# A change to a kernel

A Trainium2 kernel in Tile for eight cores. Each change is traced through the code before it is run; then its result is given, and at the end why.

## The inputs

From the reference program:

~~~python
kernel_name = 'mk_prb_d1_jaxref_r4_c99b77'
~~~

The reference program's inputs, by name, type and shape, before any split over the cores:

~~~text
L0_attn_hidden_states: bfloat16 [4, 2048, 256]
L0_attn_Wq: bfloat16 [256, 256]
L0_attn_bq: bfloat16 [256]
L0_attn_Wk: bfloat16 [256, 256]
L0_attn_bk: bfloat16 [256]
L0_attn_Wv: bfloat16 [256, 256]
L0_attn_bv: bfloat16 [256]
L0_attn_Wo: bfloat16 [256, 256]
L0_attn_bo: bfloat16 [256]
L0_ffn_wg: bfloat16 [256, 16]
L0_ffn_bg: bfloat16 [16]
L0_ffn_w1: bfloat16 [16, 256, 64]
L0_ffn_b1: bfloat16 [16, 64]
L0_ffn_w2: bfloat16 [16, 64, 256]
L0_ffn_b2: bfloat16 [16, 256]
L0_ffn_gamma: bfloat16 [256]
L0_ffn_beta: bfloat16 [256]
~~~

## The kernel

This version passes the check below.

~~~python
import numpy as np
import ml_dtypes
import concourse.bass as bass
from concourse import mybir
BF = mybir.dt.bfloat16
F32 = mybir.dt.float32
F32R = mybir.dt.float32r
I32 = mybir.dt.int32
A = mybir.ActivationFunctionType
OP = mybir.AluOpType
AX = mybir.AxisListType
ET = mybir.EngineType
ALPHA = 3.6
L_LO, L_HI = 1e-25, 1e30
QBS = [(0, 512), (512, 256), (768, 256)]
WIDTH = 1536
def input_shard_spec():
    return {"L0_attn_hidden_states": (("core_a", "core_b"), None, None)}
def _table():
    r = np.arange(128)
    ident = np.eye(128)
    blk = (r[:, None] // 32 == r[None, :] // 32)
    cmask = (r[None, :] == 32 * (r[:, None] // 32) + 16)
    g16 = (r[:, None] % 16 == r[None, :] % 16)
    tri = r[:, None] < r[None, :]
    col16 = (r % 32 == 16)[:, None]
    return np.concatenate([ident, blk, cmask, col16, g16, tri], axis=1).astype(ml_dtypes.bfloat16)
def kernel(tc, ins, outs):
    from contextlib import ExitStack
    with ExitStack() as st:
        st.enter_context(tc.manual_schedule(engines={ET.PE, ET.Activation, ET.DVE, ET.Pool}))
        _body(tc, ins, outs, st)
def _body(tc, ins, outs, st):
    from contextlib import ExitStack
    nc = tc.nc
    names = ["hidden_states", "Wq", "bq", "Wk", "bk", "Wv", "bv", "Wo", "bo"]
    x, Wq, bq, Wk, bk, Wv, bv, Wo, bo = [ins["L0_attn_" + n] for n in names]
    wg, bg, w1, b1, w2, b2, gamma, beta = [
        ins["L0_ffn_" + n] for n in ["wg", "bg", "w1", "b1", "w2", "b2", "gamma", "beta"]]
    out = outs[0]
    GROUPS = [list(range(8))]
    V, S, G, P, Y = nc.vector, nc.scalar, nc.gpsimd, nc.tensor, nc.sync
    tab = nc.inline_tensor(_table(), name="const_tab")
    halves = nc.inline_tensor(np.repeat(np.arange(8) % 2, 128).reshape(8, 128, 1).astype(np.float32), name="half_tab")
    cp = st.enter_context(tc.tile_pool(name="const", bufs=1))
    pm = st.enter_context(tc.psum_pool(name="pm", bufs=1, reuse_waits="tile"))
    qtmp = st.enter_context(tc.tile_pool(name="qtmp", bufs=2, reuse_waits="tile"))
    ph = st.enter_context(tc.tile_pool(name="phase", bufs=1, reuse_waits="tile"))
    pre = ExitStack()
    wp = pre.enter_context(tc.tile_pool(name="wp", bufs=1))
    cols = [0]
    def mm(o, l, r, start, stop, **k):
        cols[0] += r.free_size() * r.partition_size() // 128
        P.matmul(o, lhsT=l, rhs=r, start=start, stop=stop, **k)
    def tr(o, i, idn):
        cols[0] += 128
        P.transpose(o, i, idn)
    pid = nc.sync.partition_id()
    half = nc.sync.snap(pid % 2)
    other = nc.sync.snap(1 - half)
    x_sb = cp.tile([128, 2, 8, 256], BF, name="x_sb")
    xs = x_sb[:].rearrange("p o t d -> p (o t) d")
    xv = x.rearrange("b (h p t) d -> (b h) p t d", h=2, p=128)
    def xload(o, t0):
        hv = half if o == 0 else other
        Y.dma_start(out=x_sb[:, o, t0:t0 + 4], in_=xv[bass.ds(hv, 1)][:, :, t0:t0 + 4, :].rearrange("o p t d -> p (o t) d"))
    consts = cp.tile([128, 641], BF, name="consts")
    wn = {nm: wp.tile([128, 2, 256], BF, name="wn_" + nm) for nm in "kqvo"}
    def wload(nm, w, eng):
        eng.dma_start(out=wn[nm][:], in_=w.rearrange("(c p) d -> p c d", p=128))
    w1_bf = wp.tile([128, 2, 16, 64], BF, name="w1_bf")
    S.dma_start(out=consts[:, 0:385], in_=tab[:, 0:385])
    xload(0, 0)
    wload("k", Wk, S)
    wload("q", Wq, S)
    xload(0, 4)
    rows = wp.tile([1, 512], BF, name="rows")
    Y.dma_start(out=rows[:, 0:256], in_=bq.rearrange("(o n) -> o n", o=1))
    wload("v", Wv, Y)
    b1_row = wp.tile([1, 1024], BF, name="b1_row")
    for c in range(2):
        Y.dma_start(out=w1_bf[:, c], in_=w1[:, c * 128:(c + 1) * 128, :].rearrange("e p f -> p e f"))
    xload(1, 0)
    xload(1, 4)
    Y.dma_start(out=b1_row[:], in_=b1.rearrange("(o e) f -> o (e f)", o=1))
    wload("o", Wo, Y)
    Y.dma_start(out=consts[:, 385:641], in_=tab[:, 385:641])
    h_sb = cp.tile([128, 1], F32, name="h_sb")
    Y.dma_start(out=h_sb[:], in_=halves[bass.ds(pid, 1)].rearrange("o p k -> p (o k)"))
    wg_sb = cp.tile([128, 2, 16], BF, name="wg_sb")
    Y.dma_start(out=wg_sb[:], in_=wg.rearrange("(c p) e -> p c e", p=128))
    bv_row = cp.tile([1, 256], BF, name="bv_row")
    Y.dma_start(out=bv_row[:], in_=bv.rearrange("(o n) -> o n", o=1))
    def bcast(ap1d, n, name):
        t = cp.tile([128, n], BF, name=name)
        Y.dma_start(out=t[:], in_=ap1d[:].partition_broadcast(128))
        return t
    bg_b = bcast(bg, 16, "bg_b")
    w2_sb = cp.tile([128, 8, 256], BF, name="w2_sb")
    Y.dma_start(out=w2_sb[:], in_=w2.rearrange("(c two) f d -> (two f) c d", two=2))
    b2_sb = cp.tile([16, 256], BF, name="b2_sb")
    Y.dma_start(out=b2_sb[:], in_=b2[:, :])
    bo_b = bcast(bo, 256, "bo_b")
    ga_b = bcast(gamma, 256, "ga_b")
    be_b = bcast(beta, 256, "be_b")
    ident, blk, cmask = consts[:, 0:128], consts[:, 128:256], consts[:, 256:384]
    g16, tri = consts[:, 385:513], consts[:, 513:641]
    WkT = cp.tile([128, 2, 4, 4, 32], F32R, name="WkT", tag="WkT")
    WqT = cp.tile([128, 2, 4, 4, 32], F32R, name="WqT", tag="WqT")
    WvT = cp.tile([128, 2, 256], F32R, name="WvT")
    WoT = cp.tile([128, 2, 256], BF, name="WoT")
    xn = cp.tile([128, 8, 256], F32R, name="xn")
    xnT = cp.tile([128, 2, 2048], F32R, name="xnT", tag="big")
    v_aug = cp.tile([128, 16, 16, 32], BF, name="v_aug")
    k_aug = [cp.tile([128, 2048], F32R, name=f"k_aug{g}") for g in range(4)]
    q_aug = [cp.tile([128, 1024], F32R, name=f"q_aug{g}") for g in range(4)]
    hT = cp.tile([128, 8, 1024], BF, name="hT")
    kap = cp.tile([128, 4], F32, name="kap")
    bd = cp.tile([128, 4, 128], BF, name="bd")
    cb = cp.tile([128, 4], F32, name="cb")
    bq_pad = cp.tile([128, 4], F32, name="bq_pad")
    b1_sb = cp.tile([128, 8], F32, name="b1_sb")
    col16 = cp.tile([128, 1], F32, name="col16")
    identr = cp.tile([128, 128], F32R, name="identr")
    identf = cp.tile([128, 128], F32, name="identf")
    st6 = cp.tile([128, 16, 6], F32, name="st6")
    mv = cp.tile([128, 16, 2], F32, name="mv")
    rstd = cp.tile([128, 16], F32, name="rstd")
    nmr = cp.tile([128, 16], F32, name="nmr")
    eps = cp.tile([128, 1], F32, name="eps")
    mhalf = cp.tile([128, 4], F32, name="mhalf")
    okall = cp.tile([128, 8, 16], F32, name="okall")
    w1_sb = wp.tile([128, 2, 1024], F32R, name="w1_sb")
    sq = wp.tile([128, 2, 2, 512], BF, name="sq")
    onec = wp.tile([128, 1], BF, name="onec")
    def misc(dt=F32, n=512):
        return pm.tile([128, n], dt, name="mi", tag="mi")
    def bank2():
        return pm.tile([128, 512], F32, name="av", tag="av")
    def kproj_mm(g, tch, ps):
        for c in range(2):
            mm(ps, WkT[:, c, g].rearrange("p h i -> p (h i)"), xnT[:, c, tch * 512:(tch + 1) * 512], c == 0, c == 1)
    def kproj_ev(g, tch, ps):
        V.tensor_scalar(k_aug[g][:, tch * 512:(tch + 1) * 512], ps, col16[:, 0:1], None, OP.add)
    def qproj_a(g, qh, ps):
        for c in range(2):
            mm(ps, WqT[:, c, g].rearrange("p h i -> p (h i)"), xnT[:, c, qh * 512:(qh + 1) * 512], c == 0, c == 1)
        qs = qtmp.tile([128, 512], F32, name="qs")
        V.tensor_scalar(qs[:], ps, bq_pad[:, g:g + 1], 0.25, OP.add, OP.mult)
        q2 = qtmp.tile([128, 512], BF, name="q2")
        V.tensor_tensor(q2[:], qs[:], qs[:], OP.mult)
        return qs, q2
    def qproj_b(g, qh, qs, q2, cps):
        mm(cps, bd[:, g, :], q2[:], True, True)
        V.scalar_tensor_tensor(q_aug[g][:, qh * 512:(qh + 1) * 512], cps, cb[:, g:g + 1], qs[:], OP.add, OP.add)
    with tc.psum_pool(name="pp", bufs=3, reuse_waits="tile") as pp:
        def duo(dt=F32):
            return pp.tile([128, 1024 if dt != BF else 2048], dt, name="duo", tag="duo")
        V.memset(eps[:], 1e-5)
        warm = wp.tile([128, 1], F32, name="warm")
        S.activation(warm[:], eps[:], A.Sqrt)
        zero = wp.tile([128, 512], BF, name="zero")
        V.memset(zero[:], 0.0)
        V.memset(WkT[:].bitcast(F32), 0.0)
        V.memset(WqT[:].bitcast(F32), 0.0)
        V.memset(onec[:], 1.0)
        V.memset(mhalf[:], -0.5)
        bqp = wp.tile([1, 4, 4, 32], BF, name="bqp")
        V.memset(bqp[:], 0.0)
        G.memset(v_aug[:, 0:2, :, 16:32], 1.0)
        G.memset(sq[:], 0.0)
        V.tensor_copy(identr[:], ident)
        V.tensor_copy(col16[:], consts[:, 384:385])
        def warmup(n):
            ps = pm.tile([128, 512], F32, name="mi", tag="mi")
            for _ in range(n):
                mm(ps[:], zero[:, 0:128], zero[:], True, True)
        def stats(t0, n):
            for t in range(t0, t0 + n):
                V.bn_stats(st6[:, t, :], xs[:, t, :])
                V.bn_aggr(mv[:, t, :], st6[:, t, :])
        def root_own(t0):
            S.activation(rstd[:, t0:t0 + 4], mv[:, t0:t0 + 4, 1], A.Sqrt, bias=eps[:, 0:1])
        def rn_own(t0):
            r4 = rstd[:, t0:t0 + 4]
            V.reciprocal(r4, r4)
            V.scalar_tensor_tensor(nmr[:, t0:t0 + 4], mv[:, t0:t0 + 4, 0], -1.0, r4, OP.mult, OP.mult)
        def rn_other(t0):
            r4 = rstd[:, t0:t0 + 4]
            G.tensor_scalar(r4, mv[:, t0:t0 + 4, 1], 1e-5, None, OP.add)
            G.tensor_tensor(r4, r4, mhalf[:], OP.pow)
        def norm(eng, dst, t):
            if eng is S:
                S.activation(dst, xs[:, t, :], A.Identity, bias=nmr[:, t:t + 1], scale=rstd[:, t:t + 1])
            else:
                eng.tensor_scalar(dst, xs[:, t, :], mv[:, t, 0:1], rstd[:, t:t + 1], OP.subtract, OP.mult)
        def transp(t0):
            ps = duo(F32R)
            for j in range(4):
                for c in range(2):
                    tr(ps[:, c * 512 + j * 128:c * 512 + (j + 1) * 128], xn[:, t0 + j, c * 128:(c + 1) * 128], identr[:])
            S.copy(xnT[:, 0, t0 * 128:t0 * 128 + 512], ps[:, 0:512])
            V.tensor_copy(xnT[:, 1, t0 * 128:t0 * 128 + 512], ps[:, 512:1024])
        def wtrans(nm):
            ps = duo(BF)
            for dc in range(2):
                for fc in range(2):
                    tr(ps[:, dc * 256 + fc * 128:dc * 256 + (fc + 1) * 128], wn[nm][:, fc, dc * 128:(dc + 1) * 128], ident)
            src = ps[:, 0:512].rearrange("p (c f) -> p c f", c=2)
            if nm in "kq":
                dst = (WkT if nm == "k" else WqT)[:].rearrange("p c g h i -> p c (g h) i")[:, :, :, 0:16]
                S.copy(dst, src.rearrange("p c (h i) -> p c h i", i=16))
            else:
                S.copy((WvT if nm == "v" else WoT)[:], src)
        def expert_in(c8):
            ps = duo()
            for qh in range(2):
                for c in range(2):
                    mm(ps[:, qh * 512:(qh + 1) * 512], w1_sb[:, c, c8 * 128:(c8 + 1) * 128],
                       xnT[:, c, qh * 512:(qh + 1) * 512], c == 0, c == 1)
            S.activation(hT[:, c8, :], ps[:], A.Gelu, bias=b1_sb[:, c8:c8 + 1])
        warmup(4)
        wtrans("k")
        wtrans("q")
        stats(0, 4)
        root_own(0)
        stats(4, 2)
        for i, w in enumerate((WkT, WqT)):
            wv_ = w[:].rearrange("p c g h i -> p c (g h) i")[:, :, :, 0:16]
            G.tensor_tensor(sq[:, i].rearrange("p c (h i) -> p c h i", i=32)[:, :, :, 0:16], wv_, wv_, OP.mult)
        rn_own(0)
        norm(S, xn[:, 0], 0)
        norm(S, xn[:, 1], 1)
        norm(V, xn[:, 2], 2)
        norm(V, xn[:, 3], 3)
        stats(6, 2)
        root_own(4)
        wtrans("v")
        V.tensor_copy(bqp[:, :, :, 0:16], rows[:, 0:256].rearrange("o (g h i) -> o g h i", g=4, h=4))
        kps = bank2()
        for g in range(4):
            mm(kps[:, 16 + g:17 + g], bqp[:, g].rearrange("o h i -> o (h i)"), onec[0:1, :], True, True)
        transp(0)
        rn_own(4)
        norm(S, xn[:, 4], 4)
        norm(S, xn[:, 5], 5)
        norm(V, xn[:, 6], 6)
        norm(V, xn[:, 7], 7)
        for i in range(2):
            for g in range(4):
                for c in range(2):
                    mm(kps[:, i * 4 + g:i * 4 + g + 1], sq[:, i, c, g * 128:(g + 1) * 128], onec[:], c == 0, c == 1)
        for c in range(2):
            G.tensor_copy(w1_sb[:, c], w1_bf[:, c].rearrange("p e f -> p (e f)"))
        t1 = wp.tile([128, 4], F32, name="t1")
        t2 = wp.tile([128, 4], BF, name="t2")
        V.tensor_copy(kap[:], kps[:, 0:4])
        V.tensor_copy(bq_pad[:], kps[:, 16:20])
        V.tensor_tensor(t1[:], bq_pad[:], bq_pad[:], OP.mult)
        V.tensor_tensor(t1[:], t1[:], kps[:, 4:8], OP.add)
        V.scalar_tensor_tensor(t2[:], t1[:], 0.0625, kap[:], OP.mult, OP.mult)
        mps = bank2()
        mm(mps[:, 0:4], blk, t2[:], True, True)
        for c8 in range(8):
            mm(mps[:, 8 + c8:9 + c8], b1_row[:, c8 * 128:(c8 + 1) * 128], onec[0:1, :], True, True)
        mu = wp.tile([128, 4], F32, name="mu")
        V.tensor_scalar(mu[:], mps[:, 0:4], 1e-12, None, OP.max)
        V.tensor_copy(b1_sb[:], mps[:, 8:16])
        S.activation(mu[:], mu[:], A.Sqrt)
        transp(4)
        ps = misc()
        qq = qproj_a(0, 0, ps[:])
        expert_in(0)
        rmu = wp.tile([128, 4], F32, name="rmu")
        V.reciprocal(rmu[:], mu[:])
        V.scalar_tensor_tensor(rmu[:], rmu[:], -0.5 * ALPHA, kap[:], OP.mult, OP.mult)
        V.tensor_scalar(cb[:], mu[:], col16[:, 0:1], -0.5 * ALPHA, OP.mult, OP.mult)
        for g in range(4):
            V.tensor_scalar(bd[:, g, :], cmask, rmu[:, g:g + 1], None, OP.mult)
        ps = bank2()
        kproj_mm(0, 0, ps[:])
        kproj_ev(0, 0, ps[:])
        ps = misc()
        qproj_b(0, 0, *qq, ps[:])
        expert_in(1)
        xo = ph.tile([128, 8, 256], F32R, name="xo", tag="base")
        stats(8, 4)
        rn_other(8)
        expert_in(2)
        ps = bank2()
        for j in range(2):
            for c in range(2):
                mm(ps[:, j * 256:(j + 1) * 256], xnT[:, c, j * 128:(j + 1) * 128], WvT[:, c, :], c == 0, c == 1)
        V.tensor_copy(v_aug[:, 0:2, :, 0:16], ps[:].rearrange("p (t h i) -> p t h i", t=2, i=16))
        expert_in(3)
        stats(12, 4)
        rn_other(12)
        for t in range(2, 16, 2):
            G.memset(v_aug[:, t:t + 2, :, 16:32], 1.0)
        for t in range(8, 12):
            norm(V, xo[:, t - 8], t)
        for c8 in range(4, 8):
            expert_in(c8)
        wtrans("o")
        for t in range(12, 16):
            norm(V, xo[:, t - 8], t)
        V.tensor_copy(identf[:], ident)
        V.scalar_tensor_tensor(nmr[:, 8:16], mv[:, 8:16, 0], -1.0, rstd[:, 8:16], OP.mult, OP.mult)
    pre.close()
    pS = st.enter_context(tc.psum_pool(name="pS", bufs=2, reuse_waits="tile"))
    prb = st.enter_context(tc.tile_pool(name="prb", bufs=3, reuse_waits="tile"))
    osb = st.enter_context(tc.tile_pool(name="osb", bufs=2, reuse_waits="tile"))
    lp = st.enter_context(tc.tile_pool(name="late", bufs=1, reuse_waits="tile"))
    base = ph.tile([128, 8, 256], F32, name="base", tag="base")
    send = lp.tile([128, 8 * 256 + 16], BF, name="send")
    onq = lp.tile([128, 8, 256], BF, name="onq")
    G.memset(onq[:], 0.0)
    maskT = ph.tile([16, 1024], BF, name="maskT")
    def pack(qbs):
        banks = []
        for bi, (q0, w) in enumerate(qbs):
            r = 512 // w
            for g in range(4):
                for k0 in range(0, 16, r):
                    for h in range(4):
                        banks.append([(bi, g, k0 + j, h, j * w, w, q0) for j in range(r)])
        chunks = []
        for i in range(0, len(banks), WIDTH // 512):
            part_ = banks[i:i + WIDTH // 512]
            ch = [(u[:4] + (512 * n + u[4],) + u[5:], u[4]) for n, b_ in enumerate(part_) for u in b_]
            ch.sort(key=lambda e: (e[0][0], e[0][1], e[1]))
            chunks.append(([e[0] for e in ch], 512 * len(part_)))
        return chunks
    def normalise(q0, w, g, o):
        nt, t0 = w // 128, q0 // 128
        ps = misc(F32R)
        for t in range(nt):
            tr(ps[:, t * 128:(t + 1) * 128], o[:, t * 128:(t + 1) * 128], identr[:])
        pv = ps[:, 0:w].rearrange("p (t h i) -> p t h i", t=nt, h=4).bitcast(F32)
        l = osb.tile([128, 4, 4], F32, name="l")
        lv = l[:, 0:nt]
        V.tensor_copy(lv, pv[:, :, :, 16])
        rl = osb.tile([128, 4, 4], F32, name="rl")
        V.reciprocal(rl[:, 0:nt], lv)
        dst = onq[:, t0:t0 + nt, g * 64:(g + 1) * 64].rearrange("p t (h i) -> p t h i", h=4)
        V.tensor_tensor(dst, pv[:, :, :, 0:16], rl[:, 0:nt].unsqueeze(3).to_broadcast([128, nt, 4, 16]), OP.mult)
        ok = okall[:, t0:t0 + nt, 4 * g:4 * g + 4]
        V.tensor_scalar(ok, lv, L_HI, None, OP.is_le)
        V.scalar_tensor_tensor(ok, lv, L_LO, ok, OP.is_ge, OP.mult)
    def attention(qbs, lanes, done):
        chunks = pack(qbs)
        av, left = {}, {}
        hist = []
        urgent = []
        def avs(ch, p):
            for (bi, g, kt, h, c, w, q0) in ch[0]:
                if (bi, g) not in av:
                    av[bi, g] = pm.tile([128, 512], F32, name="av", tag="av")
                mm(av[bi, g][32 * h:32 * h + 32, 0:w], v_aug[:, kt, 4 * g + h, :], p[:, c:c + w],
                   kt == 0, kt == 15, tile_position=(0, 32 * h))
                left[bi, g] = left.get((bi, g), 64) - 1
                if not left[bi, g]:
                    o = osb.tile([128, 512], F32R, name="o")
                    V.tensor_copy(o[:, 0:w], av[bi, g][:, 0:w])
                    urgent.append((bi, g, o))
        def step(i):
            if urgent:
                bi, g, o = urgent.pop(0)
                q0, w = qbs[bi]
                normalise(q0, w, g, o)
                done(bi, g)
                return
            order = (0, 1) if i < 17 or i % 2 else (1, 0)
            for ln in order:
                while lanes[ln]:
                    try:
                        return next(lanes[ln][0])
                    except StopIteration:
                        lanes[ln].pop(0)
        spare = 0
        for i, ch in enumerate(chunks):
            s = pS.tile([128, WIDTH], F32, name="s")
            for n in (min(spare, 512), spare - 512):
                if n > 0:
                    mm(s[:, 0:n], w2_sb[:, 0, 0:128], w2_sb[:, 0:2].rearrange("p c d -> p (c d)")[:, 0:n], True, True)
            for (bi, g, kt, h, c, w, q0) in ch[0]:
                mm(s[:, c:c + w], k_aug[g][32 * h:32 * h + 32, kt * 128:(kt + 1) * 128],
                   q_aug[g][32 * h:32 * h + 32, q0:q0 + w], True, True, tile_position=(32 * h, 0))
            p = prb.tile([128, WIDTH], BF, name="p")
            S.activation(p[:, :ch[1]], s[:, :ch[1]], A.Exp)
            hist.append((ch, p))
            if len(hist) > 2:
                avs(*hist.pop(0))
            c0 = cols[0]
            step(i)
            spare = max(0, 256 - cols[0] + c0)
        while hist:
            avs(*hist.pop(0))
        while urgent or any(lanes):
            step(0)
    def fill_v(t0):
        ps = misc()
        for j in range(2):
            for c in range(2):
                mm(ps[:, j * 256:(j + 1) * 256], xnT[:, c, (t0 + j) * 128:(t0 + j + 1) * 128], WvT[:, c, :], c == 0, c == 1)
        V.tensor_copy(v_aug[:, t0:t0 + 2, :, 0:16], ps[:].rearrange("p (t h i) -> p t h i", t=2, i=16))
    def fill_k(tch):
        ps = misc()
        kproj_mm(0, tch, ps[:])
        kproj_ev(0, tch, ps[:])
    def fill_x(t0, c):
        ps = misc(F32R)
        for j in range(4):
            tr(ps[:, j * 128:(j + 1) * 128], xo[:, t0 - 8 + j, c * 128:(c + 1) * 128], identr[:])
        V.tensor_copy(xnT[:, c, t0 * 128:t0 * 128 + 512], ps[:])
    def rest():
        for f, *a in [(fill_v, 2), (fill_k, 1), (fill_v, 4), (fill_x, 8, 0), (fill_x, 8, 1), (fill_v, 6), (fill_k, 2),
                      (fill_v, 8), (fill_v, 10), (fill_x, 12, 0), (fill_x, 12, 1), (fill_k, 3), (fill_v, 12), (fill_v, 14)]:
            f(*a)
            yield
    def prep_k(g):
        for tch in range(4):
            ps = misc()
            kproj_mm(g, tch, ps[:])
            kproj_ev(g, tch, ps[:])
            yield
    def prep_q(g, qh):
        ps = misc()
        qs, q2 = qproj_a(g, qh, ps[:])
        yield
        ps = misc()
        qproj_b(g, qh, qs, q2, ps[:])
        yield
    state = {}
    def gate():
        xT = ph.tile([128, 2, 2048], BF, name="xT", tag="base")
        for hf in range(2):
            for c in range(2):
                ps = misc(BF, 1024)
                for j in range(8):
                    tr(ps[:, j * 128:(j + 1) * 128], xs[:, hf * 8 + j, c * 128:(c + 1) * 128], ident)
                V.tensor_copy(xT[:, c, hf * 1024:(hf + 1) * 1024], ps[:])
                yield
        lg = lp.tile([128, 16, 16], F32, name="lg")
        ps = misc()
        for t in range(16):
            for c in range(2):
                mm(ps[:, t * 16:(t + 1) * 16], xT[:, c, t * 128:(t + 1) * 128], wg_sb[:, c, :], c == 0, c == 1)
        ones = lp.tile([128, 128], BF, name="ones")
        V.memset(ones[:], 1.0)
        cs = lp.tile([128, 16], F32, name="cs")
        b3 = lambda a: a.unsqueeze(2).to_broadcast([128, 16, 16])
        e3 = lambda a: a.unsqueeze(1).to_broadcast([128, 16, 16])
        V.tensor_tensor(lg[:], ps[:, 0:256].rearrange("p (t e) -> p t e", e=16), b3(rstd[:]), OP.mult)
        yield
        ps = misc()
        for c in range(2):
            mm(ps[:, 0:16], ones[:], wg_sb[:, c, :], c == 0, c == 1)
        V.tensor_copy(cs[:], ps[:, 0:16])
        ex = lp.tile([128, 16, 16], F32, name="ex")
        V.tensor_tensor(ex[:], b3(nmr[:]), e3(cs[:]), OP.mult)
        yield
        V.tensor_tensor(lg[:], lg[:], ex[:], OP.add)
        V.tensor_tensor(lg[:], lg[:], e3(bg_b[:]), OP.add)
        m1 = lp.tile([128, 16], F32, name="m1")
        V.tensor_reduce(m1[:], lg[:], AX.X, OP.max)
        V.tensor_tensor(lg[:], lg[:], b3(m1[:]), OP.subtract)
        yield
        S.activation(ex[:], lg[:], A.Exp)
        yield
        V.tensor_reduce(m1[:], ex[:], AX.X, OP.add)
        V.reciprocal(m1[:], m1[:])
        V.tensor_tensor(ex[:], ex[:], b3(m1[:]), OP.mult)
        yield
        V.tensor_reduce(m1[:], ex[:], AX.X, OP.max)
        V.tensor_tensor(lg[:], ex[:], b3(m1[:]), OP.is_ge)
        yield
        V.scalar_tensor_tensor(lg[:], lg[:], -4.0, ex[:], OP.mult, OP.add)
        V.tensor_reduce(m1[:], lg[:], AX.X, OP.max)
        yield
        V.tensor_scalar(m1[:], m1[:], 0.0, None, OP.max)
        V.tensor_tensor(lg[:], ex[:], b3(m1[:]), OP.is_ge)
        V.tensor_tensor(ex[:], ex[:], lg[:], OP.mult)
        yield
        allm = cp.tile([128, 8, 128], F32, name="allm")
        mine = lp.tile([128, 128], F32, name="mine")
        V.tensor_copy(mine[:], ex[:, 0:8, :].rearrange("p t e -> p (t e)"))
        with tc.collective(replica_groups=GROUPS, shared_outs=[allm[:]], sems=1) as cc:
            inc = cc.remote_dma_broadcast_einops(allm[:], mine[:], remote_sem=cc.sems[0], repeat="R p f -> S p R f")
            cc.wait_inc(cc.sems[0], inc, acquire=[allm[:]])
        state["ex"], state["allm"] = ex, allm
        yield
    def denominators():
        allm, ex = state["allm"], state["ex"]
        dn = lp.tile([128, 2, 128], F32, name="dn")
        for par in range(2):
            V.tensor_tensor(dn[:, par], allm[:, par], allm[:, par + 2], OP.add)
            V.tensor_tensor(dn[:, par], dn[:, par], allm[:, par + 4], OP.add)
            V.tensor_tensor(dn[:, par], dn[:, par], allm[:, par + 6], OP.add)
            yield
        V.tensor_scalar(dn[:], dn[:], 1e-6, None, OP.add)
        V.reciprocal(dn[:, 0], dn[:, 0])
        yield
        V.reciprocal(dn[:, 1], dn[:, 1])
        h1 = lp.tile([128, 1], F32, name="h1")
        V.tensor_scalar(h1[:], h_sb[:], -1.0, 1.0, OP.mult, OP.add)
        yield
        rd = lp.tile([128, 2, 128], F32, name="rd")
        V.tensor_scalar(rd[:, 0], dn[:, 0], h1[:, 0:1], None, OP.mult)
        V.scalar_tensor_tensor(rd[:, 0], dn[:, 1], h_sb[:, 0:1], rd[:, 0], OP.mult, OP.add)
        V.tensor_scalar(rd[:, 1], dn[:, 1], h1[:, 0:1], None, OP.mult)
        V.scalar_tensor_tensor(rd[:, 1], dn[:, 0], h_sb[:, 0:1], rd[:, 1], OP.mult, OP.add)
        exf = ex[:].rearrange("p (o t) e -> p o (t e)", o=2)
        V.scalar_tensor_tensor(rd[:], exf, 4.0, rd[:], OP.mult, OP.mult)
        state["rd"] = rd
        yield
    def select():
        rd = state["rd"]
        RT = lp.tile([128, 256], F32, name="RT")
        ps = misc()
        for o in range(2):
            tr(ps[:, o * 128:(o + 1) * 128], rd[:, o], identf[:])
        V.tensor_copy(RT[:], ps[:, 0:256])
        cand = lp.tile([128, 1], I32, name="cand")
        V.memset(cand[:], 1 << 30)
        cnt = lp.tile([128, 1], BF, name="cnt")
        kb = lp.tile([128, 1], I32, name="kb")
        junk = lp.tile([128, 256], BF, name="junk")
        for bit in range(30, -1, -1):
            V.tensor_scalar(junk[:], RT[:], cand[:].bitcast(F32)[:, 0:1], None, OP.is_ge, OP.add, accum_out=cnt[:])
            yield
            ps = misc()
            mm(ps[:, 0:1], g16, cnt[:], True, True)
            V.tensor_scalar(kb[:], ps[:, 0:1], 1023.5, float(1 << bit), OP.is_lt, OP.mult)
            V.scalar_tensor_tensor(cand[:], cand[:], (1 << bit) >> 1, kb[:], OP.bitwise_or, OP.bitwise_xor)
        T = cand
        Tf = T[:].bitcast(F32)[:, 0:1]
        gtT = lp.tile([128, 256], BF, name="gtT")
        eqT = lp.tile([128, 256], BF, name="eqT")
        cg = lp.tile([128, 1], F32, name="cg")
        ce = lp.tile([128, 1], F32, name="ce")
        V.tensor_scalar(gtT[:], RT[:], Tf, None, OP.is_gt, OP.add, accum_out=cg[:])
        V.tensor_scalar(eqT[:], RT[:], Tf, None, OP.is_equal)
        V.tensor_reduce(ce[:], eqT[:, 128:256], AX.X, OP.add)
        V.tensor_tensor(ce[:], ce[:], h_sb[:], OP.mult)
        yield
        bc = lp.tile([128, 2, 128], BF, name="bc")
        V.tensor_copy(bc[:, 0], cg[:].to_broadcast([128, 128]))
        V.tensor_copy(bc[:, 1], ce[:].to_broadcast([128, 128]))
        ge = lp.tile([128, 2, 8, 16], BF, name="ge")
        ps = misc(BF, 1024)
        tr(ps[:, 0:128], gtT[:, 0:128], ident)
        tr(ps[:, 128:256], eqT[:, 0:128], ident)
        V.tensor_copy(ge[:].rearrange("p a t e -> p (a t e)"), ps[:, 0:256])
        yield
        ps = misc()
        mm(ps[:, 0:16], bc[:, 0], g16[:, 0:16], True, False)
        mm(ps[:, 0:16], bc[:, 1], g16[:, 0:16], False, False)
        for t in range(8):
            mm(ps[:, 0:16], tri, ge[:, 1, t], False, t == 7)
        lim = lp.tile([128, 16], F32, name="lim")
        V.tensor_scalar(lim[:], ps[:, 0:16], -1.0, 1024.0, OP.mult, OP.add)
        cum = lp.tile([128, 8, 16], F32, name="cum")
        V.memset(cum[:, 0], 0.0)
        for t in range(7):
            V.tensor_tensor(cum[:, t + 1], cum[:, t], ge[:, 1, t], OP.add)
            if t == 3:
                yield
        yield
        V.tensor_tensor(cum[:], cum[:], lim[:].unsqueeze(1).to_broadcast([128, 8, 16]), OP.is_lt)
        V.tensor_tensor(cum[:], cum[:], ge[:, 1], OP.mult)
        mk = lp.tile([128, 8, 16], BF, name="mk")
        V.tensor_tensor(mk[:], cum[:], ge[:, 0], OP.add)
        yield
        ps = misc(BF, 1024)
        for t in range(8):
            tr(ps[0:16, t * 128:(t + 1) * 128], mk[:, t, :], ident)
        V.tensor_copy(maskT[:], ps[0:16, :])
        md = nc.dram_tensor("mask_rows", [16, 1024], BF)
        Y.dma_start(out=md[:, :], in_=maskT[:])
        mb = cp.tile([128, 8, 1024], BF, name="mb", tag="big")
        for two in range(2):
            src = md[:, :].rearrange("(c two) t -> two c t", two=2)[two]
            Y.dma_start(out=mb[two * 64:(two + 1) * 64], in_=src.partition_broadcast(64))
        state["mb"] = mb
        yield
    one1 = lp.tile([1, 1], BF, name="one1")
    G.memset(one1[:], 1.0)
    bo2 = lp.tile([128, 256], F32, name="bo2")
    def ffn():
        bvr = lp.tile([128, 2, 128], BF, name="bvr")
        ps = misc()
        for c in range(2):
            mm(ps[:, c:c + 1], bv_row[:, c * 128:(c + 1) * 128], one1[:], True, True)
        for c in range(2):
            V.tensor_copy(bvr[:, c], ps[:, c:c + 1].to_broadcast([128, 128]))
        yield
        ps = misc()
        for c in range(2):
            mm(ps[:, 0:256], bvr[:, c], WoT[:, c, :], c == 0, c == 1)
        V.tensor_tensor(bo2[:], ps[:, 0:256], bo_b[:], OP.add)
        V.tensor_tensor(bo2[:], bo2[:], be_b[:], OP.add)
        xr = [cp.tile([128, 4, 256], F32, name=f"xr{w}", tag=w) for w in ("WkT", "WqT")]
        for t in range(8):
            G.tensor_tensor(xr[t // 4][:, t % 4], xs[:, t, :], bo2[:], OP.add)
        yield
        mb = state["mb"]
        for c8 in range(0, 8, 2):
            V.tensor_tensor(hT[:, c8:c8 + 2], hT[:, c8:c8 + 2], mb[:, c8:c8 + 2], OP.mult)
            yield
        mv2 = lp.tile([128, 8, 2], F32, name="mv2")
        for t in range(8):
            ps = misc()
            for c8 in range(8):
                if c8 == 4:
                    yield
                mm(ps[:, 0:256], hT[:, c8, t * 128:(t + 1) * 128], w2_sb[:, c8, :], c8 == 0, False)
            mm(ps[:, 0:256], maskT[:, t * 128:(t + 1) * 128], b2_sb[:], False, True)
            V.tensor_tensor(base[:, t], ps[:, 0:256], xn[:, t, :], OP.add)
            s6 = osb.tile([128, 6], F32, name="s6")
            V.bn_stats(s6[:], base[:, t])
            V.bn_aggr(mv2[:, t], s6[:])
            yield
        ve = lp.tile([128, 8], F32, name="ve")
        V.tensor_scalar(ve[:], mv2[:, :, 1], 1e-5, None, OP.add)
        yi = lp.tile([128, 8], I32, name="yi")
        V.tensor_scalar(yi[:], ve[:].bitcast(I32), 1, None, OP.logical_shift_right)
        V.tensor_scalar(yi[:], yi[:], -1.0, float(0x5f3759df), OP.mult, OP.add)
        y = yi[:].bitcast(F32)
        tt = lp.tile([128, 8], F32, name="tt")
        yield
        for n in range(4):
            V.tensor_tensor(tt[:], y, y, OP.mult)
            V.tensor_tensor(tt[:], tt[:], ve[:], OP.mult)
            V.tensor_scalar(tt[:], tt[:], -0.5, 1.5, OP.mult, OP.add)
            V.tensor_tensor(y, y, tt[:], OP.mult)
            if n % 2:
                yield
        for t in range(8):
            V.scalar_tensor_tensor(base[:, t], base[:, t], mv2[:, t, 0:1], ga_b[:], OP.subtract, OP.mult)
            V.scalar_tensor_tensor(base[:, t], base[:, t], y[:, t:t + 1], xr[t // 4][:, t % 4], OP.mult, OP.add)
            if t % 2:
                yield
    def project(t, src_add, dst, chunks):
        ps = misc(BF, 1024)
        onT = osb.tile([128, 256], BF, name="onT")
        lo, n = chunks[0][0], len(chunks)
        for c, _, _ in chunks:
            tr(ps[:, c * 128:(c + 1) * 128], onq[:, t, c * 128:(c + 1) * 128], ident)
        V.tensor_copy(onT[:, lo * 128:(lo + n) * 128], ps[:, lo * 128:(lo + n) * 128])
        yield
        ps = misc()
        for i, (c, r0, r1) in enumerate(chunks):
            mm(ps[:, 0:256], onT[r0:r1, c * 128:(c + 1) * 128], WoT[r0:r1, c, :], i == 0, i == n - 1)
        V.tensor_tensor(dst, ps[:, 0:256], src_add, OP.add)
        yield
    ov = out.rearrange("b (h p t) d -> (b h) p t d", h=2, p=128)
    ALL = [(0, 0, 128), (1, 0, 128)]
    FIRST3 = [(0, 0, 128), (1, 0, 64)]
    LAST1 = [(1, 64, 128)]
    def exchange(t0, nt, name, extra=0):
        n = nt * 256 + extra
        every = cp.tile([128, 8, n], BF, name="every" + name, tag="big")
        with tc.collective(replica_groups=GROUPS, shared_outs=[every[:]], sems=1) as cc:
            inc = cc.remote_dma_broadcast_einops(every[:], send[:, t0 * 256:t0 * 256 + n], remote_sem=cc.sems[0], repeat="R p f -> S p R f")
            cc.wait_inc(cc.sems[0], inc, acquire=[every[:]])
        for r in range(8):
            Y.dma_start(out=ov[r][:, t0:t0 + nt, :], in_=every[:, r, 0:nt * 256].rearrange("p (t d) -> p t d", d=256))
        return every
    def block_out(q0, w, name):
        t0, nt = q0 // 128, w // 128
        for t in range(t0, t0 + nt):
            yield from project(t, base[:, t], send[:, t * 256:(t + 1) * 256], ALL)
        exchange(t0, nt, name)
        yield
    part = lp.tile([128, 2, 256], F32, name="part")
    def partial_out(q0, w):
        t0, nt = q0 // 128, w // 128
        for t in range(t0, t0 + nt):
            yield from project(t, base[:, t], part[:, t - t0], FIRST3)
    def blend(a, b, at):
        for n, _ in enumerate(b):
            yield
            if n in at:
                next(a)
                yield
    def queries(qh, gs):
        a, b = [prep_q(g, qh) for g in gs]
        for it in (a, b, a, b):
            next(it)
            yield
    lead = [rest()] + [blend(prep_q(g, 0), prep_k(g), (0, 2)) for g in (1, 2, 3)] + [queries(1, (0, 1)), queries(1, (2, 3))]
    lanes = [lead, [gate(), denominators(), select(), ffn()]]
    def done(bi, g):
        if g == 3 and bi < len(QBS) - 1:
            lanes[1].append(block_out(*QBS[bi], f"{bi}"))
        if g == 2 and bi == len(QBS) - 1:
            lanes[0].append(partial_out(*QBS[bi]))
    attention(QBS, lanes, done)
    q0, w = QBS[-1]
    t0, nt = q0 // 128, w // 128
    gens = [project(t, part[:, t - t0], send[:, t * 256:(t + 1) * 256], LAST1) for t in range(t0, t0 + nt)]
    for g_ in gens:
        for _ in g_:
            pass
    exchange(t0, nt, "l")
~~~

## The check

Each version is built for the chip and then run in the instruction-level simulator with its race detector on. The run must end, and the outputs must be finite and agree with the reference within bounds. A version can fail by a data race, a semaphore race, a deadlock, NaN or inf, wrong values, a read of memory that it has not written, or a refusal by the build. The simulator fills memory that was never written with NaN and refuses most reads of bytes that still belong to an earlier tile. Tile gives a tile its slot at its first write; tiles of one tag take their slots in the order in which the code first writes them, while other ready work may be reordered; a deadlock over slots is found when the kernel is built. The race detector takes semaphore waits and drains, with what follows from them, as order. Queue order serves between TensorE's matmuls and transposes, except in the row-tile case below; on another engine it does not order a compute instruction's write after an earlier compute instruction's read, whatever the distance. It also counts as data races, when nothing orders them, two engines on one PSUM bank and 32-partition quadrant, reads included; two matmuls from different row tiles of one tiling mode into one bank and quadrant; and two Pool instructions in which different Q7 cores both read or both write the same 16 partitions, the cores being counted from each operand's start partition. A wait on an engine's compute instruction covers its earlier compute instructions. Most reads of SBUF or PSUM bytes last written under another tensor's name are refused, padding included.

## Change 1, to the kernel above

~~~diff
--- before.py
+++ after.py
@@ -308,7 +308,7 @@
         V.scalar_tensor_tensor(nmr[:, 8:16], mv[:, 8:16, 0], -1.0, rstd[:, 8:16], OP.mult, OP.mult)
     pre.close()
     pS = st.enter_context(tc.psum_pool(name="pS", bufs=2, reuse_waits="tile"))
-    prb = st.enter_context(tc.tile_pool(name="prb", bufs=3, reuse_waits="tile"))
+    prb = st.enter_context(tc.tile_pool(name="prb", bufs=4, reuse_waits="tile"))
     osb = st.enter_context(tc.tile_pool(name="osb", bufs=2, reuse_waits="tile"))
     lp = st.enter_context(tc.tile_pool(name="late", bufs=1, reuse_waits="tile"))
     base = ph.tile([128, 8, 256], F32, name="base", tag="base")
@@ -351,21 +351,35 @@
         chunks = pack(qbs)
         av, left = {}, {}
         hist = []
-        urgent = []
-        def avs(ch, p):
+        urgent, held = [], []
+        quads = {}
+        def collect(ch, p):
             for (bi, g, kt, h, c, w, q0) in ch[0]:
+                quads.setdefault((bi, g, kt), []).append((h, p, c, w))
+        def avs(i, drain=False):
+            for key in sorted(k for k in quads if len(quads[k]) == 4):
+                bi, g, kt = key
                 if (bi, g) not in av:
                     av[bi, g] = pm.tile([128, 512], F32, name="av", tag="av")
-                mm(av[bi, g][32 * h:32 * h + 32, 0:w], v_aug[:, kt, 4 * g + h, :], p[:, c:c + w],
-                   kt == 0, kt == 15, tile_position=(0, 32 * h))
-                left[bi, g] = left.get((bi, g), 64) - 1
-                if not left[bi, g]:
+                    left[bi, g] = 16
+                first, last = left[bi, g] == 16, left[bi, g] == 1
+                for h, p, c, w in sorted(quads.pop(key), key=lambda e: e[0]):
+                    mm(av[bi, g][32 * h:32 * h + 32, 0:w], v_aug[:, kt, 4 * g + h, :], p[:, c:c + w],
+                       first, last, tile_position=(0, 32 * h))
+                left[bi, g] -= 1
+                if last:
                     o = osb.tile([128, 512], F32R, name="o")
                     V.tensor_copy(o[:, 0:w], av[bi, g][:, 0:w])
-                    urgent.append((bi, g, o))
+                    urgent.append((i, bi, g, o))
+                    if not drain:
+                        return
         def step(i):
-            if urgent:
-                bi, g, o = urgent.pop(0)
+            if held:
+                if next(held[0]) != "hold":
+                    held.pop()
+                return
+            if urgent and urgent[0][0] < i:
+                _, bi, g, o = urgent.pop(0)
                 q0, w = qbs[bi]
                 normalise(q0, w, g, o)
                 done(bi, g)
@@ -374,7 +388,9 @@
             for ln in order:
                 while lanes[ln]:
                     try:
-                        return next(lanes[ln][0])
+                        if next(lanes[ln][0]) == "hold":
+                            held.append(lanes[ln][0])
+                        return
                     except StopIteration:
                         lanes[ln].pop(0)
         spare = 0
@@ -390,14 +406,16 @@
             S.activation(p[:, :ch[1]], s[:, :ch[1]], A.Exp)
             hist.append((ch, p))
             if len(hist) > 2:
-                avs(*hist.pop(0))
+                collect(*hist.pop(0))
+            avs(i)
             c0 = cols[0]
             step(i)
-            spare = max(0, 256 - cols[0] + c0)
+            spare = max(0, 256 - cols[0] + c0) if lanes[0] else 0
         while hist:
-            avs(*hist.pop(0))
+            collect(*hist.pop(0))
+        avs(len(chunks), True)
         while urgent or any(lanes):
-            step(0)
+            step(len(chunks) + 1)
     def fill_v(t0):
         ps = misc()
         for j in range(2):
@@ -583,7 +601,8 @@
             src = md[:, :].rearrange("(c two) t -> two c t", two=2)[two]
             Y.dma_start(out=mb[two * 64:(two + 1) * 64], in_=src.partition_broadcast(64))
         state["mb"] = mb
-        yield
+        for _ in range(5):
+            yield
     one1 = lp.tile([1, 1], BF, name="one1")
     G.memset(one1[:], 1.0)
     bo2 = lp.tile([128, 256], F32, name="bo2")
@@ -613,7 +632,7 @@
             ps = misc()
             for c8 in range(8):
                 if c8 == 4:
-                    yield
+                    yield "hold"
                 mm(ps[:, 0:256], hT[:, c8, t * 128:(t + 1) * 128], w2_sb[:, c8, :], c8 == 0, False)
             mm(ps[:, 0:256], maskT[:, t * 128:(t + 1) * 128], b2_sb[:], False, True)
             V.tensor_tensor(base[:, t], ps[:, 0:256], xn[:, t, :], OP.add)
~~~

### Trace

1. Hunks in order.
   - `prb` goes from 3 to 4 bufs, each slot 1536 bf16 (3072 B per partition).
   - `avs` splits in two. `collect` files pieces under `quads[(bi, g, kt)]`, and `avs(i, drain)` issues the matmuls into the `av` tag only when four heads are present. `left` now counts 16 quads, and `urgent` entries carry the iteration.
   - `step` gains `held` and the test `urgent[0][0] < i`. The lane loop records a generator that yields `"hold"`.
   - The chunk loop runs `collect`, `avs(i)`, `step(i)`. `spare` is 0 once `lanes[0]` is empty. The tail drains.
   - `select` ends with 5 yields instead of 1. `ffn` yields `"hold"` at `c8 == 4`, with an `mi` tile open.

2. Space. The `const` pool adds up to about 141.4 KB, `qtmp` to 6.1 KB, `phase` to 10.2 KB, `prb` to 4 × 3072 = 12,288 B, `osb` to about 5.4 KB and `late` to about 22 KB, near 197 KB in all. The Trainium skill's SBUF page gives roughly 208 KiB (212,992 B) usable, so about 15 KB remain.

3. Can quads pile up? For w = 512, `r = 1`, so quad kt is four consecutive banks. For w = 256, `r = 2`, so four banks carry two kts. Bank-quad q holds banks 4q..4q+3 and its last bank lies in chunk (4q+3)//3.
   - q = 0, 1, 2, 3 give chunks 1, 2, 3, 5. Mid-run, q = 15 and 16 give 21 and 22. The end is q = 126 in chunk 169 and q = 127 in chunk 170.
   - At most one bank-quad ripens per chunk, so the early `return` after `last` leaves nothing behind. With w = 256, kt 14 sorts before kt 15 and both are issued before it.

4. Does a `p` slot get rewritten before its last read is coded? Chunk i-4 is collected in iteration i-2. A four-bank quad spans exactly two three-bank chunks, so its last piece waits for chunk i-3, collected at i-1, and `avs(i-1)` reads it. The exp of iteration i takes that slot with the readers already ahead of it in code. Four slots cover p(i-3)..p(i); the fifth tile finds a released one, so there is no slot cycle.

5. Accumulation flags. `first` is `left == 16`, at kt 0 because keys are sorted; `last` is the sixteenth quad. The four heads write partitions 32h..32h+31 of one bank, each with its own start. The PSUM page of the Trainium skill states that the clear acts per bank and 32-partition quadrant, so one head's start leaves the others' sums. All four use row position 0 over 128 rows, only column tiles differing. Each head gets 16 matmuls, as before.

6. `av` has one slot. The copy `V.tensor_copy(o[:, 0:w], av[bi, g][:, 0:w])` is coded right after the last quad, and the next group's first matmul comes at least one chunk later. Tile waits for the copy. `w` after the loop is the width of that key's pieces.

7. Is another `mi` tile coded while `ffn` holds one? With one `mi` slot and PE in manual order, that would be a cycle: the newcomer waits for a release whose matmuls stand behind it. `if held:` is tested first in `step`, before `urgent` and the lanes. `avs` uses `av`, and spare columns use `s`. The resume reaches the plain yield after `bn_aggr`, giving None, so `held.pop()` runs. Nothing takes `mi` in between.

8. Lane 0 by hand: `rest` 14, three blends of 6, two `queries` of 4, 40 steps. Iterations 0–16 give 17, then odd ones. Before i = 21 there are 19: 14 plus five of blend 1, ending with `qproj_b`. Chunk 21 (bank 64) is the first to need `q_aug[1]`, so it is written in time. Normalise for (0,0) moves from 23 to 24, for (0,1) from 44 to 45. Group 2 (chunk 42) needs 25 steps and has 30. Step 40 falls at i = 63; group 3 starts at chunk 64 and needs 31.

9. Lane 1: `gate` 13, `denominators` 5, `select` 41 (31 bits, then 10), `ffn` 29; 88 in all.
   - Evens from 18 to 64 less i = 24 give 23; 65 gives 24; 66 normalises (0,2). Step 45 is at 87, and 88 normalises (0,3) and appends the first `block_out`.
   - `mb` is written at step 55, i = 99, long after `xnT`'s last reader at 63. `ffn` begins at 104; its `xr` tiles come after the `WkT`/`WqT` readers.
   - First hold: i = 111, finished at 112. At 120 the (1,2) normalise is ready but a hold is open, so it runs at 121. Steps end at i = 135 after (1,3) at 130.

10. Does `partial_out` read `base` too early? (2,2) finishes chunk 159, is stamped 161, and `done` appends `partial_out` at 162. `ffn`'s last `base` write is near 135. `block_out` 0 runs from 136 to 145 with a break at 141, and `block_out` 1 from 146 to 150, both behind `ffn` in lane 1. The columns of g = 3 not yet normalised in `onq` hold the zeros of `G.memset(onq[:], 0.0)`.

11. Tail. Chunks 169 and 170 are collected, then `avs(171, True)` issues the rest and stamps 171; `step(172)` satisfies `171 < 172`. The last chunk's exp covers 1024 columns, and only those are named by its pieces. The loop empties `urgent` and pops exhausted generators, so Python terminates.

12. Removed spare matmuls. They wrote `s[:, 0:n]`, later overwritten by start=True score matmuls, which name every column the exp reads. Reuse of an `s` slot still waits for the exp of chunk i-2, itself behind its score matmuls; row tiles from different heads in a reused bank are thus separated without the spare ones. Within a chunk each bank holds one h.

13. No fault follows from these steps. The riskiest new access is the exp write into the slot of p(i-4) while quads hold pieces back; `bufs=4`, with one bank-quad per chunk, closes it. The open `mi` tile is closed by `if held:` standing first. A pass is forecast, with residual doubt on slot handling and schedule shifts.

Verdict before the run: it passes the check (chance of passing: 88 in 100).

### Result

The version passed the check.

## Why change 1 passed

A near version deadlocked:

~~~text
concourse.bass_interp.DeadlockException: Deadlock detected!
Tile mi_2498 (needed by I-2499, InstMatmult from kernel.py::57) is waiting for a slot of tag 'mi' (without tag= or offset=, a tile's tag is its name) of pool 'pm' (bufs=1); all of that tag's slots are held by mi_2475.
If the tiles on a line above must be live at the same time, raise bufs= for their tag or give some of them another tag.
Core 0, ins I-2500, InstMatmult from kernel.py::57 deadlocked waiting for instruction I-2499, InstMatmult from kernel.py::57 to start in instruction I-2500
[cut]
~~~

From that version to this one:

~~~diff
--- before.py
+++ after.py
@@ -352,5 +352,5 @@
         av, left = {}, {}
         hist = []
-        urgent = []
+        urgent, held = [], []
         quads = {}
         def collect(ch, p):
@@ -375,4 +375,8 @@
                         return
         def step(i):
+            if held:
+                if next(held[0]) != "hold":
+                    held.pop()
+                return
             if urgent and urgent[0][0] < i:
                 _, bi, g, o = urgent.pop(0)
@@ -385,5 +389,7 @@
                 while lanes[ln]:
                     try:
-                        return next(lanes[ln][0])
+                        if next(lanes[ln][0]) == "hold":
+                            held.append(lanes[ln][0])
+                        return
                     except StopIteration:
                         lanes[ln].pop(0)
@@ -627,5 +633,5 @@
             for c8 in range(8):
                 if c8 == 4:
-                    yield
+                    yield "hold"
                 mm(ps[:, 0:256], hT[:, c8, t * 128:(t + 1) * 128], w2_sb[:, c8, :], c8 == 0, False)
             mm(ps[:, 0:256], maskT[:, t * 128:(t + 1) * 128], b2_sb[:], False, True)
~~~

The easiest place to break is the one `mi` slot. `ffn` stops at `c8 == 4` with its `mi` tile half accumulated, and `step` could then code another `misc()` tile ahead of the second half. Under `tc.manual_schedule` the PE keeps code order. The newcomer's first matmul would wait for the slot, and the matmuls that free the slot would stand behind it. That rule comes from the code and the message.

The counts make the meeting real. With the five closing yields in `select`, `ffn` begins at i = 104, and its tile t = 4 opens at i = 119. The (1,2) `urgent` entry is stamped 119, so it becomes ready at i = 120. In the near version it would be served there, likely the tile `mi_2498` held up by `mi_2475`. The message gives line 57 for the waiting instructions, which is the `P.transpose` in `tr` with which `normalise` fills its `mi` tile. It does not name the code behind `mi_2475`. This version tests `if held:` first, finishes the tile at i = 120 and normalises at 121.

The kernel before the change had the plain `yield` too. It served entries in the iteration that produced them and started `ffn` at i = 100. By count, the normalises at 108 and 119 fell just after a tile had closed. Only that alignment protected it.

The trace in hindsight. The forecast was right, and step 7 decided it: it asks whether an `mi` tile can be coded while `ffn` holds one, and closes this with `if held:`. Step 9 found the very meeting, "At 120 the (1,2) normalise is ready but a hold is open". The recount agrees: 40 steps in lane 0, 88 in lane 1, 171 chunks, about 197 KB.

One detail is false. Step 9 puts the last reader of `xnT` at 63, but lane 0's step 40 is a `qproj_b`, which does not read `xnT`; the last `qproj_a` is step 38, at i = 59. The conclusion stands, as `mb` is written at 99.

Step 13 ranked the `p` slot as the riskiest access. The near run failed on the `mi` slot, which that step named second. The pass settles the doubt on slot handling in the build and simulator, and nothing about the chip.

To carry over. When a change shifts the iteration in which interleaved generators run, list every yield that leaves a tile of a one-slot tag half written on an in-order engine. Count whether other code can take that tag there, or find the line that forbids it.
